# Last-batch layer norm statistics: work moved from the Pool engine to the Vector engine

A Trainium2 kernel in raw Bass, reviewed for correctness before it was run.

## The reference

~~~python
import numpy as np
import jax
import jax.numpy as jnp
def _softmax(x, axis=-1):
    return jax.nn.softmax(x, axis=axis)
def _gelu(x):
    return jax.nn.gelu(x, approximate=True)
def _silu(x):
    return jax.nn.silu(x)
def _sigmoid(x):
    return jax.nn.sigmoid(x)
def _layernorm(x, axis=-1, eps=1e-05):
    m = jnp.mean(x, axis=axis, keepdims=True)
    v = jnp.var(x, axis=axis, keepdims=True)
    return (x - m) / jnp.sqrt(v + eps)
def _scatter_add(tgt, idx, src, axis=0):
    return tgt.at[idx].add(src)
def _segment_sum(src, seg, n):
    return jax.ops.segment_sum(src, seg, n)
kernel_name = 'mk_sandwich_d1_jaxref_r4_2e9ffb'
def setup_inputs(seed: int=0):
    np.random.seed(seed)
    _w = jnp.asarray
    def _L0_attn_setup():
        import math
        import jax, jax.numpy as jnp
        import numpy as np
        N_HEADS = 16
        D_EMBED = 256
        key = jax.random.key(seed)
        ks = jax.random.split(key, 5)
        b, l, d = (2, 512, D_EMBED)
        return {'x': jax.random.normal(ks[0], (b, l, d), dtype=jnp.float32), 'w_in': jax.random.normal(ks[1], (3 * d, d), dtype=jnp.float32) * 0.02, 'b_in': jax.random.normal(ks[2], (3 * d,), dtype=jnp.float32) * 0.02, 'w_out': jax.random.normal(ks[3], (d, d), dtype=jnp.float32) * 0.02, 'b_out': jax.random.normal(ks[4], (d,), dtype=jnp.float32) * 0.02}
    _L0_attn_in = _L0_attn_setup()
    def _L0_ffn_setup():
        import jax, jax.numpy as jnp
        import numpy as np
        B, S, D, F, E, R = (4, 512, 256, 1024, 8, 4)
        key = jax.random.key(seed)
        ks = jax.random.split(key, 8)
        s_in = 1.0 / np.sqrt(D)
        s_ff = 1.0 / np.sqrt(F)
        return {'hidden_states': jax.random.normal(ks[0], (B, S, D), jnp.float32), 'gate_W': jax.random.normal(ks[1], (E, D), jnp.float32) * s_in, 'gate_b': jnp.zeros((E,), jnp.float32), 'wi_W': jax.random.normal(ks[2], (F, D), jnp.float32) * s_in, 'wi_b': jnp.zeros((F,), jnp.float32), 'wo_W': jax.random.normal(ks[3], (D, F), jnp.float32) * s_ff, 'wo_b': jnp.zeros((D,), jnp.float32), 'lora_A': jax.random.normal(ks[4], (E, R, D), jnp.float32) * s_in, 'lora_B': jax.random.normal(ks[5], (E, F, R), jnp.float32) * 0.02}
    _L0_ffn_in = _L0_ffn_setup()
    _d = {'L0_attn_x': _L0_attn_in['x'], 'L0_attn_w_in': _L0_attn_in['w_in'], 'L0_attn_b_in': _L0_attn_in['b_in'], 'L0_attn_w_out': _L0_attn_in['w_out'], 'L0_attn_b_out': _L0_attn_in['b_out'], 'L0_ffn_gate_W': _L0_ffn_in['gate_W'], 'L0_ffn_gate_b': _L0_ffn_in['gate_b'], 'L0_ffn_wi_W': _L0_ffn_in['wi_W'], 'L0_ffn_wi_b': _L0_ffn_in['wi_b'], 'L0_ffn_wo_W': _L0_ffn_in['wo_W'], 'L0_ffn_wo_b': _L0_ffn_in['wo_b'], 'L0_ffn_lora_A': _L0_ffn_in['lora_A'], 'L0_ffn_lora_B': _L0_ffn_in['lora_B']}
    _x0 = _d['L0_attn_x']
    _d['L0_attn_x'] = jax.random.normal(jax.random.fold_in(jax.random.key(seed), 1), (8, 512, 256), dtype=_x0.dtype)
    del _x0
    return _d
def reference(L0_attn_x, L0_attn_w_in, L0_attn_b_in, L0_attn_w_out, L0_attn_b_out, L0_ffn_gate_W, L0_ffn_gate_b, L0_ffn_wi_W, L0_ffn_wi_b, L0_ffn_wo_W, L0_ffn_wo_b, L0_ffn_lora_A, L0_ffn_lora_B):
    def _L0_attn_ref(x, w_in, b_in, w_out, b_out):
        import math
        import jax, jax.numpy as jnp
        import numpy as np
        N_HEADS = 16
        D_EMBED = 256
        b, l, d = x.shape
        h = N_HEADS
        scale = 1.0 / math.sqrt(d // h)
        x_proj = (x @ w_in.T + b_in).reshape(b, l, h, -1)
        q, k, v = jnp.split(x_proj, 3, axis=-1)
        att = jnp.einsum('blhd,bmhd->blmh', q, k) * scale
        att = jax.nn.softmax(att, axis=2)
        opt = jnp.einsum('blmh,blhd->blhd', att, v).reshape(b, l, d)
        return opt @ w_out.T + b_out
    def _L0_ffn_ref(hidden_states, gate_W, gate_b, wi_W, wi_b, wo_W, wo_b, lora_A, lora_B):
        import jax, jax.numpy as jnp
        import numpy as np
        B, S, D, F, E, R = (4, 512, 256, 1024, 8, 4)
        x = hidden_states
        logits = jnp.einsum('bsd,ed->bse', x, gate_W) + gate_b
        top1 = jnp.argmax(jax.nn.softmax(logits, axis=-1), axis=-1)
        base = jnp.einsum('bsd,fd->bsf', x, wi_W) + wi_b
        out = jnp.zeros_like(x)
        for i in range(lora_A.shape[0]):
            lora = jnp.einsum('bsr,fr->bsf', jnp.einsum('bsd,rd->bsr', x, lora_A[i]), lora_B[i])
            inter = jax.nn.relu(base + lora)
            expert_out = jnp.einsum('bsf,df->bsd', inter, wo_W) + wo_b
            mask = (top1 == i).astype(x.dtype)[..., None]
            out = out + mask * expert_out
        return out
    x = L0_attn_x
    x = x + _layernorm(_L0_attn_ref(_layernorm(x, axis=-1), L0_attn_w_in, L0_attn_b_in, L0_attn_w_out, L0_attn_b_out), axis=-1)
    x = x + _layernorm(_L0_ffn_ref(_layernorm(x, axis=-1), L0_ffn_gate_W, L0_ffn_gate_b, L0_ffn_wi_W, L0_ffn_wi_b, L0_ffn_wo_W, L0_ffn_wo_b, L0_ffn_lora_A, L0_ffn_lora_B), axis=-1)
    return x
_drawn_inputs = setup_inputs
def setup_inputs(seed=0):
    import zlib
    import numpy as np
    out = dict(_drawn_inputs(seed))
    spreads = {'L0_ffn_gate_b': (0.0, 0.1), 'L0_ffn_wi_b': (0.0, 0.1), 'L0_ffn_wo_b': (0.0, 0.1)}
    factors = {}
    for name, (base, spread) in spreads.items():
        noise = np.random.default_rng([zlib.crc32(name.encode()), seed]).standard_normal(out[name].shape)
        drawn = base * np.exp(spread * noise) if base else spread * noise
        out[name] = jnp.asarray(drawn.astype(out[name].dtype))
    for name, factor in factors.items():
        out[name] = (out[name] * factor).astype(out[name].dtype)
    return out
~~~

## The kernel before

This version passed the check below.

Parts that the change does not touch are left out, as marked.

~~~python
from contextlib import ExitStack
import numpy as np
import concourse.bass as bass
from concourse import mybir
F32 = mybir.dt.float32
F32R = mybir.dt.float32r
ALU = mybir.AluOpType
ACT = mybir.ActivationFunctionType
AX_X = mybir.AxisListType.X
B, L, D, H, F, E, R = 8, 512, 256, 16, 1024, 8, 4
NT = L // 128
EPS = 1e-5
QK = (0, 2, 1, 3)
PIECES = 3
XB = 5
PAIRS = 32
IDLE, FULL = (25, 6, 4), (5, 20, 26, 31, 36, 38, 42, 46, 60, 68, 72, 75, 77, 81, 86, 87, 94, 95, 97, 100, 102, 103,
                           104, 105, 109, 110, 112, 116, 121, 126)
NS = 5
GATE_STEPS, MASK_STEPS = 10, 4
CONSTS, LATE = 11, 23
ALL, HALVES = (0, 1, 2, 3), ((0, 1), (2, 3))
def flat(ap):
    return ap.rearrange("p a b -> p (a b)")
def sandwich(nc, x, wqk, wv, bqk, wout, wgate, wi, lora, wib, wo, bfree, bg, ident, out):
    with ExitStack() as ctx:
        def sb(name, shape, dt=F32):
            return ctx.enter_context(nc.sbuf_tensor(name, shape, dt))
        def sem(name):
            return ctx.enter_context(nc.semaphore(name))
        ps = [ctx.enter_context(nc.psum_tensor(f"ps{i}", [128, 512], F32)) for i in range(NS)]
        pu = [ctx.enter_context(nc.psum_tensor(f"pu{i}", [128, 512], F32)) for i in range(8 - NS)]
# ... lines 33 to 56 left out
        ones_r = sb("ones_r", [128, 128], F32R)
        halves = sb("halves", [128, NT])
        w8 = sb("w8", [128, NT, E])
        nmax = sb("nmax", [128, 8])
# ... lines 61 to 63 left out
        st6 = [sb(f"st6_{i}", [128, NT, 6]) for i in range(3)]
        mv = [sb(f"mv_{i}", [128, NT, 2]) for i in range(3)]
        nmr = [sb(f"nmr_{i}", [128, 3, NT]) for i in range(3)]
        gs = sb("gs", [128, NT, 40])
        g8 = sb("g8", [128, 6, NT, E])
# ... lines 69 to 101 left out
        f2_tile_ps, y2_tile_here, tile_stored = sem("f2_tile_ps"), sem("y2_tile_here"), sem("tile_stored")
        stats = [sem(f"stats{i}") for i in range(4)]
        rstd = [sem(f"rstd{i}") for i in range(4)]
        normed = [sem(f"normed{i}") for i in range(4)]
        added = [None, sem("added1"), None, sem("added3")]
        v_whole, y2_whole = sem("v_whole"), sem("y2_whole")
        logits_here, gated, gate_exped, masked = (sem(n) for n in ("logits_here", "gated", "gate_exped", "masked"))
# ... lines 109 to 111 left out
        def stage(b, i):
            buf = y2 if i % 2 else xn if b == B - 2 else y
            return flat(buf[:]).rearrange("p (f l) -> p f l", f=2)
        def place(g):
# ... lines 116 to 120 left out
        def cols(h):
            return slice(256 * h, 256 * h + 256)
        def parts(bank):
            return bank[:].rearrange("p (c l) -> p c l", c=2)
# ... lines 125 to 133 left out
        def tensor(e):
            turn = [0]
            def take(unit, signal, value):
                while turn[0] % len(banks) in filling:
                    turn[0] += 1
                i = turn[0] % len(banks)
                turn[0] += 1
                if i in held:
# ... lines 142 to 145 left out
            def three(out_, lT, r, chunks, first, last):
                for n, c in enumerate(chunks):
                    for j, (a, b_) in enumerate(((0, 0), (0, 1), (1, 0))):
                        p = e.matmul(out_, lT(a, c), r(b_, c), start=first and n == 0 and j == 0,
                                     stop=last and n == len(chunks) - 1 and j == 2)
                return p
            def run_idle(bank, n):
# ... lines 153 to 157 left out
            def score(i):
# ... lines 159 to 162 left out
                if i in (0, 8):
                    e.wait_ge(first_stacked[c][0], 64)
                    e.wait_ge(first_stacked[c][1], 64)
                elif i % 16 == 0 or b_last(g) and i % 8 == 0:
                    e.wait_ge(stacked[piece % PIECES], pieces_at(piece))
                if i >= NS:
                    e.wait_ge(exped, i - NS + 1)
                if 4 <= i < 4 * PAIRS + 4 and i - 4 not in FULL:
                    run_idle(ps[i % NS], 1)
                st = stack[:, piece % PIECES]
                e.matmul(ps[i % NS][:], st[:, 1 - p, c, t * 128:(t + 1) * 128], st[:, 2, c, :], start=True,
                         stop=True).then_inc(scored, 1)
            def gates(out_, yt):
# ... lines 176 to 178 left out
                return e.matmul(out_[0:80], wg_r[:, 1, :], yt(0, 1), start=False, stop=True)
            def transposes(bank, src, c):
                for t in range(NT):
                    p = e.transpose(bank[:, t * 128:(t + 1) * 128], src[:, t, c * 128:(c + 1) * 128], id_s[:])
                return p
            def x_t(b, c):
# ... lines 185 to 195 left out
            def value(b, t):
                if here(b):
                    u, k = divmod(t, 2)
                    if k == 0:
                        filling.add(take(("v", b, u), v_here, 2 * b + u + 1))
                    o = bank_of["v", b, u][:, k * 256:(k + 1) * 256]
                    p = three(o, lambda a, c: xnT[:, a, c, t * 128:(t + 1) * 128], lambda a, c: wv_r[:, a, c, :],
# ... lines 203 to 211 left out
            def project(b, t):
                if here(b):
                    u, k = divmod(t, 2)
                    if b == 0 and t == 0:
                        e.wait_ge(wout_loaded, 16)
                    if k == 0:
                        filling.add(take(("y", b, u), y_here, 2 * b + u + 1))
                        e.wait_ge(oT_here, 2 * b + (u + 1 if b == B - 1 else 2))
                    o = bank_of["y", b, u][:, k * 256:(k + 1) * 256]
                    for c in range(2):
# ... lines 222 to 251 left out
            def f1(b, f):
                if here(b):
                    left = (f1_here, 6 * b + f + 1) if f < 6 else (f1_last_low, 2 * b + f - 5)
                    bank = banks[take(("f1", b, f), *left)]
                    three(bank[:], lambda a, c: wi_r[:, a, c, f * 128:(f + 1) * 128], lambda a, c: yT[:, a, c, :],
# ... lines 257 to 262 left out
            def f2(b, t, part):
                if here(b):
                    u, k = divmod(t, 2)
                    if k == 0 and part == 0:
                        filling.add(take(("f2", b, u), y2_here, 2 * b + u + 1))
                    o = bank_of["f2", b, u][:, k * 256:(k + 1) * 256]
                    if t == 0:
# ... lines 270 to 272 left out
                    p = three(o, lambda a, f: inter[:, a, f, t * 128:(t + 1) * 128], lambda a, f: wo_r[:, a, f, :],
                              range(4 * part, 4 * part + 4), part == 0, part == 1)
                    if part and k:
                        p.then_inc(f2_ps, 1)
                        filling.clear()
            def turn_half(name, src, b, h, left, there, wait):
                bank = banks[take((name, b, h), left, 2 * b + h + 1)]
                e.wait_ge(*wait)
                for c in range(2):
                    for t in HALVES[h]:
                        n = 256 * c + 128 * (t % 2)
                        p = e.transpose(bank[:, n:n + 128], src[:, t, c * 128:(c + 1) * 128], id_s[:])
                p.then_inc(there, 1)
            def o_half(h):
# ... lines 287 to 348 left out
            def more_banks():
                for i in range(NS):
                    held[len(banks)] = (exped, 2 * PAIRS * B)
                    banks.append(ps[i])
            def slot(s):
# ... lines 354 to 406 left out
        def scalar(e):
            def exponential(i):
# ... lines 409 to 411 left out
                h = 8 * c + 2 * (piece % 4) + p
                if b >= 2 and k == 0:
                    e.wait_ge(ratioed, 2 * (b - 2) + 2)
                e.wait_ge(maxed, i + 1)
# ... lines 416 to 421 left out
            def q_k(b, m):
                if here(b):
                    if m == QK[0] and b:
                        for piece in range(max(4 * b - 4, 1), 4 * b):
                            e.wait_ge(stacked[piece % PIECES], pieces_at(piece))
# ... lines 427 to 464 left out
            def f1(b, f):
                if here(b):
# ... lines 467 to 470 left out
                    if f == 4:
                        e.wait_ge(f1_pool_low, 3 * b + 1)
                    elif f == 2 and b:
                        e.wait_ge(added[3], 4 * b)
                    e.activation(stage(b, f // 2)[:, f % 2, :], bank_of["f1", b, f][:], ACT.Relu).then_inc(f1_here, 1)
# ... lines 476 to 494 left out
            def gate_exp_half(h):
                ts = slice(2 * h, 2 * h + 2)
                e.wait_ge(gated, GATE_STEPS * (B - 1 + h) + 2)
                e.activation(g8[:, 1, ts], g8[:, 0, ts], ACT.Exp).then_inc(gate_exped, 1)
# ... lines 499 to 506 left out
            def f2(b, u):
                if here(b):
                    e.wait_ge(f2_ps, 2 * b + u + 1)
                    if b and u == 0:
                        e.wait_ge(added[3], 4 * b)
                    e.activation(flat(y2[:, 2 * u:2 * u + 2, :]), bank_of["f2", b, u][:], ACT.Copy).then_inc(y2_here, 1)
# ... lines 513 to 573 left out
        def vector(e):
# ... lines 575 to 579 left out
            def low(to, bank, high, signal):
                e.tensor_tensor(to, bank[:], high.bitcast(F32), ALU.subtract).then_inc(signal, 1)
            def x_t(b, c):
                if here(b):
                    e.wait_ge(xnT_high, 2 * b + c + 1)
                    low(xnT[:, 1, c], bank_of["xnT", b, c], xnT[:, 0, c], xnT_low)
            def q_k(b, m):
                if here(b):
                    e.wait_ge(qk_high, 4 * b + QK.index(m) + 1)
                    e.scalar_tensor_tensor(qk[:, m // 2 * 2 + 1, m % 2], bank_of["qk", b, m][:], bqk_s[:, m:m + 1],
                                           qk[:, m // 2 * 2, m % 2].bitcast(F32), ALU.add,
                                           ALU.subtract).then_inc(qk_low, 1)
            def y_t(b, c):
                if here(b):
                    e.wait_ge(yT_high, 2 * b + c + 1)
                    low(yT[:, 1, c], bank_of["yT", b, c], yT[:, 0, c], yT_low)
            def y_half(h):
                b = B - 1
                e.wait_ge(yT_high, 2 * b + h + 1)
                e.tensor_tensor(yT_last[:, 1, :, cols(h)], parts(bank_of["yT", b, h]),
                                yT_last[:, 0, :, cols(h)].bitcast(F32), ALU.subtract).then_inc(yT_low, 1)
            def f1_last(b, f):
                if here(b):
                    e.wait_ge(f1_last_high, 2 * b + f - 5)
                    e.scalar_tensor_tensor(inter[:, 1, f, :], bank_of["f1", b, f][:], 0.0,
                                           inter[:, 0, f, :].bitcast(F32), ALU.max, ALU.subtract).then_inc(f1_last_low, 1)
            def f1_half(h, i):
                fs = slice(2 * i, 2 * i + 2)
                e.wait_ge(f1_high, 4 * h + i + 1)
                e.scalar_tensor_tensor(inter[:, 1, fs, cols(h)], parts(bank_of["f1", B - 1, h, i]), 0.0,
                                       inter[:, 0, fs, cols(h)].bitcast(F32), ALU.max, ALU.subtract).then_inc(f1_low, 1)
            def tile_stats(i, n, src, t):
                e.bn_stats(st6[n][:, t, :], src[:, t, :]).then_inc(stats[i], 1)
            def whole_stats(i, n, b, ts):
                e.wait_ge(stats[i], 8 * b + 2 * ts[0] + len(ts))
                for t in ts:
                    e.bn_aggr(mv[n][:, t, :], st6[n][:, t, :]).then_inc(stats[i], 1)
            def x_stats(b):
                if here(b):
                    e.wait_ge(x_loaded[b % XB], 16 * (b // XB + (b % XB > 0)))
                    if b:
                        e.wait_ge(normed[0], 4 * b)
                    for t in ALL:
                        tile_stats(0, 0, xb[:, b % XB], t)
                    whole_stats(0, 0, b, ALL)
            def project(b, u):
                if here(b):
                    e.wait_ge(y_ps, 2 * b + u + 1)
                    n = b - 1 if b < B - 1 else b - 2
                    if n >= 0:
                        e.wait_ge(f1_pool_low, 3 * n + 3)
                    if b == 0:
                        e.wait_ge(bf_loaded, 16)
                    e.tensor_tensor(y[:, 2 * u:2 * u + 2, :], parts(bank_of["y", b, u]),
                                    bf[:, 1, :].unsqueeze(1).to_broadcast([128, 2, D]), ALU.add).then_inc(y_here, 1)
            def y_stats(b, ts=ALL):
                if here(b):
                    for t in ts:
                        if t % 2 == 0:
                            e.wait_ge(y_here, 2 * b + t // 2 + 1)
                        tile_stats(1, 1, y, t)
                    whole_stats(1, 1, b, ts)
            def sum_stats(b, ts=ALL):
                if here(b):
                    for t in ts:
                        e.wait_ge(added[1], 4 * b + t + 1)
                        tile_stats(2, 1, xb[:, b % XB], t)
                    whole_stats(2, 1, b, ts)
            def y2_stats(b, ts=ALL):
                if here(b):
                    for t in ts:
                        if t % 2 == 0:
                            e.wait_ge(y2_whole, 4 * b + 2 * (t // 2) + 2)
# ... lines 653 to 664 left out
            def ratio_half(h):
                b, ts = B - 1, slice(2 * h, 2 * h + 2)
                e.wait_ge(exped, 2 * PAIRS * b + PAIRS * (h + 1))
                e.wait_ge(scaled, 4 * b)
# ... lines 669 to 671 left out
            def wide(i, ts):
                return g1[:, i, ts].unsqueeze(2).to_broadcast([128, ts.stop - ts.start, E])
            def gate_1(b, h=0, ts=slice(0, NT)):
                if here(b):
                    n = GATE_STEPS * (b + h)
# ... lines 677 to 679 left out
                    e.wait_ge(gated, n + 1)
                    e.tensor_tensor(g8[:, 0, ts], lg, wide(0, ts), ALU.subtract).then_inc(gated, 1)
            def gate_2(b, h=0, ts=slice(0, NT)):
                if here(b):
                    n = GATE_STEPS * (b + h)
                    e.wait_ge(gate_exped, b + h + 1)
                    e.tensor_reduce(g1[:, 1, ts], g8[:, 1, ts], AX_X, ALU.add).then_inc(gated, 1)
                    e.wait_ge(gated, n + 3)
                    e.reciprocal(g1[:, 2, ts], g1[:, 1, ts]).then_inc(gated, 1)
                    e.wait_ge(gated, n + 4)
                    e.tensor_tensor(g8[:, 2, ts], g8[:, 1, ts], wide(2, ts), ALU.mult).then_inc(gated, 1)
                    e.wait_ge(gated, n + 5)
                    e.tensor_reduce(g1[:, 3, ts], g8[:, 2, ts], AX_X, ALU.max).then_inc(gated, 1)
                    e.wait_ge(gated, n + 6)
                    e.tensor_tensor(g8[:, 3, ts], g8[:, 2, ts], wide(3, ts), ALU.is_equal).then_inc(gated, 1)
            def gate_3(b, h=0, ts=slice(0, NT)):
                if here(b):
                    n = GATE_STEPS * (b + h)
                    e.wait_ge(gated, n + 7)
                    e.tensor_tensor(g8[:, 4, ts], g8[:, 3, ts], w8[:, ts], ALU.mult).then_inc(gated, 1)
                    e.wait_ge(gated, n + 8)
                    e.tensor_reduce(g1[:, 4, ts], g8[:, 4, ts], AX_X, ALU.max).then_inc(gated, 1)
                    e.wait_ge(gated, n + 9)
                    if b:
                        e.wait_ge(masked, MASK_STEPS * b)
                    e.tensor_tensor(g8[:, 5, ts], g8[:, 4, ts], wide(4, ts), ALU.is_equal).then_inc(gated, 1)
            def gate_half(step, h):
                (gate_1, gate_2, gate_3)[step - 1](B - 1, h, slice(2 * h, 2 * h + 2))
            def last_stats(t):
                if t == 0:
                    e.wait_ge(added[3], 4 * (B - 1))
                e.wait_ge(f2_tile_ps, t + 1)
                e.tensor_tensor(y2[:, t, :], bank_of["f2", B - 1, t][:, 0:256], bf[:, 2, :],
                                ALU.add).then_inc(y2_tile_here, 1)
                e.wait_ge(y2_tile_here, t + 1)
                tile_stats(3, 2, y2, t)
                whole_stats(3, 2, B - 1, (t,))
            def norm(i, n, dst, src, b, ts):
                e.wait_ge(rstd[i], (6 if i in (1, 2) else 3) * b + 3 + 3 * (ts[0] // len(ts)))
                for t in ts:
                    e.tensor_scalar(dst[:, t, :], src[:, t, :], nmr[n][:, 0, t:t + 1], nmr[n][:, 2, t:t + 1], ALU.add,
                                    ALU.mult).then_inc(normed[i], 1)
            def add(i, src, b, ts):
                e.wait_ge(normed[i], 4 * b + ts[-1] + 1)
                for t in ts:
                    e.tensor_tensor(xb[:, b % XB, t, :], xb[:, b % XB, t, :], src[:, t, :], ALU.add).then_inc(added[i], 1)
            for t in ALL:
                e.wait_ge(x0_loaded[t], 16)
                tile_stats(0, 0, xb[:, 0], t)
            whole_stats(0, 0, 0, ALL)
            e.wait_ge(stats[0], 8)
            e.tensor_scalar(nmr[0][:, 1, :], mv[0][:, :, 1], EPS, None, ALU.add).then_inc(rstd[0], 2)
            e.wait_ge(rstd[0], 3)
            for t in ALL:
                e.tensor_scalar(xn[:, t, :], xb[:, 0, t, :], mv[0][:, t, 0:1], nmr[0][:, 2, t:t + 1], ALU.subtract,
                                ALU.mult).then_inc(normed[0], 1)
            e.wait_ge(bqk_loaded, 16)
            e.tensor_scalar(bqk_s[:, 0:2], bqk_s[:, 0:2], 0.25, None, ALU.mult).then_inc(qk_split, 1)
            for i, (lo, hi, k) in enumerate(((0, 256, 0.25), (256, 512, 1.0))):
                e.wait_ge(wqk_high, i + 1)
                e.scalar_tensor_tensor(wqk_r[:, 1, :, lo:hi], wqk_st[:, :, lo:hi], k,
                                       wqk_r[:, 0, :, lo:hi].bitcast(F32), ALU.mult, ALU.subtract).then_inc(qk_split, 1)
            x_t(0, 0), x_t(0, 1)
            e.wait_ge(v_split, 1)
            e.tensor_tensor(wv_r[:, 1], wv_st, wv_r[:, 0].bitcast(F32), ALU.subtract).then_inc(v_split, 1)
            q_k(0, 0), q_k(0, 2), q_k(0, 1), q_k(0, 3)
            x_stats(1)
            maximum(0), maximum(1)
            def slot(s):
                maximum(2 * PAIRS * b + s + 2)
            b = 0
            slot(0), slot(1), slot(2), slot(3), slot(4), slot(5), slot(6), slot(7), slot(8), slot(9), slot(10)
            slot(11), slot(12), slot(13), slot(14), slot(15), slot(16), x_t(b + 1, 0), x_t(b + 1, 1), slot(17)
            slot(18), slot(19), slot(20), slot(21), slot(22), slot(23), slot(24), slot(25), slot(26), slot(27)
            slot(28), slot(29), slot(30), slot(31), q_k(b + 1, 0), q_k(b + 1, 2), slot(32), slot(33), slot(34)
            slot(35), slot(36), slot(37), slot(38), q_k(b + 1, 1), slot(39), slot(40), slot(41), slot(42), slot(43)
# ... lines 756 to 778 left out
                slot(35), slot(36), slot(37), slot(38), q_k(b + 1, 0), slot(39), slot(40), slot(41), slot(42)
                q_k(b + 1, 2), gate_1(b - 1), slot(43), gate_2(b - 1), slot(44), gate_3(b - 1), slot(45), slot(46)
                q_k(b + 1, 1), y2_stats(b - 2, HALVES[1]), slot(47), slot(48), q_k(b + 1, 3), slot(49), slot(50)
                slot(51), slot(52), slot(53), slot(54), slot(55), slot(56), slot(57), slot(58), slot(59), slot(60)
                slot(61), slot(62), slot(63)
            b = B - 1
            ratio(b - 1), ratio_whole(b - 1), slot(0), slot(1), slot(2), slot(3), f1_last(b - 2, 6), slot(4)
            slot(5), slot(6), slot(7), slot(8), f1_last(b - 2, 7), slot(9), project(b - 1, 0)
            y_stats(b - 1, HALVES[0]), slot(10), project(b - 1, 1), slot(11), slot(12), y_stats(b - 1, HALVES[1])
            slot(13), slot(14), slot(15), sum_stats(b - 1, HALVES[0]), slot(16), slot(17), slot(18), slot(19)
            slot(20), slot(21), sum_stats(b - 1, HALVES[1]), slot(22), slot(23), slot(24), slot(25), slot(26)
            slot(27), slot(28), slot(29), y_t(b - 1, 0), y_t(b - 1, 1), y2_stats(b - 2, HALVES[0]), slot(30)
            ratio_half(0), slot(31), slot(32), slot(33), slot(34), gate_1(b - 1), slot(35), gate_2(b - 1)
            gate_3(b - 1), slot(36), y2_stats(b - 2, HALVES[1]), slot(37), slot(38), slot(39), slot(40), slot(41)
            slot(42), slot(43), project(b, 0), slot(44), slot(45), y_stats(b, HALVES[0]), slot(46), slot(47)
            slot(48), slot(49), slot(50), slot(51), slot(52), sum_stats(b, HALVES[0]), slot(53), slot(54), slot(55)
            slot(56), slot(57), slot(58), slot(59), slot(60), slot(61), ratio_half(1), f1_last(b - 1, 6)
            f1_last(b - 1, 7), project(b, 1), y_stats(b, HALVES[1]), y_half(0), norm(1, 1, y, y, b, HALVES[1])
            add(1, y, b, HALVES[1]), sum_stats(b, HALVES[1]), gate_half(1, 0), gate_half(2, 0)
            norm(2, 1, y, xb[:, b % XB], b, HALVES[1]), gate_half(3, 0), y_half(1), gate_half(1, 1), gate_half(2, 1)
            gate_half(3, 1), f1_half(0, 0), f1_half(0, 1), f1_half(0, 2), f1_half(0, 3), y2_stats(b - 1, HALVES[0])
            y2_stats(b - 1, HALVES[1]), f1_half(1, 0), f1_half(1, 1), f1_half(1, 2), f1_half(1, 3), last_stats(0)
            last_stats(1), norm(3, 2, y2, y2, b, (0,)), norm(3, 2, y2, y2, b, (1,)), last_stats(2), last_stats(3)
            norm(3, 2, y2, y2, b, (2,)), add(3, y2, b, (0,)), add(3, y2, b, (1,)), add(3, y2, b, (2,))
            norm(3, 2, y2, y2, b, (3,)), add(3, y2, b, (3,))
        def pool(e):
            def spread(i, n, b, ts=ALL):
                s = slice(ts[0], ts[-1] + 1)
                k = (6 if i in (1, 2) else 3) * b + 3 * (ts[0] // len(ts))
                e.wait_ge(stats[i], 8 * b + 2 * ts[-1] + 2)
                e.tensor_scalar(nmr[n][:, 0, s], mv[n][:, s, 0], -1.0, None, ALU.mult).then_inc(rstd[i], 1)
                e.tensor_scalar(nmr[n][:, 1, s], mv[n][:, s, 1], EPS, None, ALU.add).then_inc(rstd[i], 1)
                e.wait_ge(rstd[i], k + 2)
                e.tensor_tensor(nmr[n][:, 2, s], nmr[n][:, 1, s], halves[:, s], ALU.pow).then_inc(rstd[i], 1)
                return k + 3
            def norm(i, n, dst, src, b, ts=ALL):
                e.wait_ge(rstd[i], spread(i, n, b, ts))
                for t in ts:
                    e.tensor_scalar(dst[:, t, :], src[:, t, :], nmr[n][:, 0, t:t + 1], nmr[n][:, 2, t:t + 1], ALU.add,
                                    ALU.mult).then_inc(normed[i], 1)
            def add(i, src, b, ts=ALL):
                e.wait_ge(normed[i], 4 * b + ts[-1] + 1)
                for t in ts:
                    e.tensor_tensor(xb[:, b % XB, t, :], xb[:, b % XB, t, :], src[:, t, :], ALU.add).then_inc(added[i], 1)
            def mask(b, h=0, ts=slice(0, NT)):
                if here(b):
                    n, nt = MASK_STEPS * (b + h), ts.stop - ts.start
                    mlf = ml[:, ts].rearrange("p t e r -> p t (e r)")
                    e.wait_ge(gated, GATE_STEPS * (b + h) + GATE_STEPS)
                    e.tensor_tensor(ml[:, ts], gs[:, ts, 8:40].rearrange("p t (e r) -> p t e r", e=E),
                                    g8[:, 5, ts].unsqueeze(3).to_broadcast([128, nt, E, R]), ALU.mult).then_inc(masked, 1)
                    e.wait_ge(masked, n + 1)
                    e.tensor_copy(mh[:, ts], mlf).then_inc(masked, 1)
                    if b:
                        e.wait_ge(lt_ps, b)
                    e.wait_ge(masked, n + 2)
                    e.tensor_copy(ms[:, ts, 0:64].rearrange("p t (k r) -> p t k r", k=2),
                                  mh[:, ts].bitcast(F32).unsqueeze(2).to_broadcast([128, nt, 2, 32])).then_inc(masked, 1)
                    e.tensor_tensor(ms[:, ts, 64:96], mlf, mh[:, ts].bitcast(F32), ALU.subtract).then_inc(masked, 1)
            def mask_half(h):
                mask(B - 1, h, slice(2 * h, 2 * h + 2))
            def x_norm(b):
                if here(b):
                    if b:
                        e.wait_ge(xnT_ps, 2 * b)
                    norm(0, 0, xn, xb[:, b % XB], b)
            def scale_tiles(b, ts):
                for t in ts:
                    vt = vo[:, b % 2, t, :].rearrange("p (h d) -> p h d", h=H)
                    e.tensor_tensor(vt, vt, sone[:, t, :].unsqueeze(2).to_broadcast([128, H, 16]),
                                    ALU.mult).then_inc(scaled, 1)
# ... lines 850 to 859 left out
            def v_bias(b):
                e.wait_ge(v_here, 2 * b + 2)
                for t in ALL:
                    e.tensor_tensor(vo[:, b % 2, t, :], vo[:, b % 2, t, :], bf[:, 0, :], ALU.add).then_inc(v_whole, 1)
            def y2_bias(b, u):
                if here(b):
                    e.wait_ge(y2_here, 2 * b + u + 1)
                    for t in HALVES[u]:
                        e.tensor_tensor(y2[:, t, :], y2[:, t, :], bf[:, 2, :], ALU.add).then_inc(y2_whole, 1)
            def f1_lows(b, part, i):
                if here(b):
# ... lines 871 to 875 left out
                    e.tensor_tensor(inter[:, 1, f:f + 2, :], whole, high.bitcast(F32),
                                    ALU.subtract).then_inc(f1_pool_low, 1)
            def y_norm(b, ts):
                if here(b):
                    norm(1, 1, y, y, b, ts), add(1, y, b, ts)
            def sum_norm(b, ts):
                if here(b):
                    norm(2, 1, y, xb[:, b % XB], b, ts)
            def y2_norm(b):
                if here(b):
                    norm(3, 2, y2, y2, b), add(3, y2, b)
            def half(i):
                return slice(512 * i, 512 * i + 512)
            def late_halves(n, parts, loaded, value):
                e.wait_ge(loaded, value)
                for to, whole in parts:
                    e.tensor_copy(to[:, 0], whole).then_inc(late, 1)
                for i, (to, whole) in enumerate(parts):
                    e.wait_ge(late, n + i + 1)
                    e.tensor_tensor(to[:, 1], whole, to[:, 0].bitcast(F32), ALU.subtract).then_inc(late, 1)
            e.memset(ones_r[:].bitcast(F32), 1.0).then_inc(const_set, 1)
            e.memset(halves[:], -0.5).then_inc(const_set, 1)
            for i in range(E):
                e.memset(w8[:, :, i:i + 1], float(E - i)).then_inc(const_set, 1)
# ... lines 900 to 902 left out
            e.wait_ge(const_set, CONSTS)
            e.wait_ge(rstd[0], 2)
            e.tensor_tensor(nmr[0][:, 2, :], nmr[0][:, 1, :], halves[:], ALU.pow).then_inc(rstd[0], 1)
            e.wait_ge(normed[0], 4)
            first_piece(e, 0, 1)
            first_piece(e, 1, 1)
            x_norm(1)
            late_halves(0, [(wi_r[:, :, 0, half(i)], wi_st[:, half(i)]) for i in range(2)], wi_loaded, 16)
            late_halves(4, [(wo_r[:, :, 2 * i:2 * i + 2], wo_st[:, 2 * i:2 * i + 2]) for i in range(4)], wo_loaded, 16)
            late_halves(12, [(wi_r[:, :, 1, half(i)], wi_st[:, half(i)]) for i in range(2)], wi_loaded, 32)
            late_halves(16, [(wg_r[:].rearrange("p c (a m) -> p a c m", a=2), wg_s[:])], wg_loaded, 16)
            e.wait_ge(lora_loaded, 32)
            e.wait_ge(late, 18)
            for i in range(2):
                e.tensor_copy(lb_r[:, half(i)], lst[:, half(i)]).then_inc(late, 1)
            e.wait_ge(late, 20)
            e.tensor_tensor(rl, lst[96:97], lb_r[96:97].bitcast(F32), ALU.subtract).then_inc(late, 1)
            e.wait_ge(late, 21)
            e.tensor_tensor(lb_r[32:64], lst[32:64], lb_r[32:64].bitcast(F32), ALU.subtract).then_inc(late, 1)
            e.wait_ge(id_loaded, 16)
            e.wait_ge(late, 22)
            e.tensor_tensor(fold[:], id_s[0:80, 0:40], id_s[0:80, 40:80], ALU.add).then_inc(late, 1)
            e.wait_ge(late, LATE)
            e.wait_ge(bf_loaded, 16)
            v_bias(0)
            b = 1
            scale(b - 1), x_norm(b + 1), v_bias(b), y_norm(b - 1, HALVES[0]), y_norm(b - 1, HALVES[1])
            sum_norm(b - 1, HALVES[0]), sum_norm(b - 1, HALVES[1]), mask(b - 1), f1_lows(b - 1, 0, 0)
            f1_lows(b - 1, 0, 1)
            for b in range(2, B - 1):
                scale(b - 1), f1_lows(b - 2, 1, 0), x_norm(b + 1), y_norm(b - 1, HALVES[0])
                y_norm(b - 1, HALVES[1]), sum_norm(b - 1, HALVES[0]), sum_norm(b - 1, HALVES[1]), y2_bias(b - 2, 0)
                v_bias(b), y2_bias(b - 2, 1), mask(b - 1), y2_norm(b - 2), f1_lows(b - 1, 0, 0)
                f1_lows(b - 1, 0, 1)
            b = B - 1
            scale(b - 1), f1_lows(b - 2, 1, 0), y_norm(b - 1, HALVES[0]), y_norm(b - 1, HALVES[1])
            sum_norm(b - 1, HALVES[0]), sum_norm(b - 1, HALVES[1]), y2_bias(b - 2, 0), v_bias(b), scale_half(0)
            y2_bias(b - 2, 1), mask(b - 1), y2_norm(b - 2), y_norm(b, HALVES[0]), f1_lows(b - 1, 0, 0)
            f1_lows(b - 1, 0, 1), f1_lows(b - 1, 1, 0), scale_half(1), sum_norm(b, HALVES[0])
            spread(1, 1, b, HALVES[1]), spread(2, 1, b, HALVES[1]), y2_bias(b - 1, 0), mask_half(0), mask_half(1)
            y2_bias(b - 1, 1), y2_norm(b - 1), spread(3, 2, b, (0,)), spread(3, 2, b, (1,)), spread(3, 2, b, (2,))
            spread(3, 2, b, (3,))
        def sync(e):
            def load_x(b):
                if here(b):
                    if b >= XB:
                        e.wait_ge(stored[b % XB], 16 * (b // XB))
                    e.dma_start(xb[:, b % XB], x[b].rearrange("(t p) d -> p t d", p=128)).then_inc(x_loaded[b % XB], 16)
            def stacks(b, j):
                if here(b):
                    piece = 4 * b + j
                    ring = piece % PIECES
                    e.wait_ge(qk_low, 4 * b + 4)
                    if j >= PIECES and b == B - 1:
                        e.wait_ge(scored, 2 * PAIRS * b + (8 if j == PIECES else 40))
                    elif piece >= PIECES:
                        e.wait_ge(scored, 16 * (piece - PIECES) + 16)
                    for p in range(2):
                        for t in range(4):
                            qa, ka, s = t // 2, 2 + t % 2, 2 * (j % 4) + p
                            dst = stack[64 * p + t:64 * p + 64:4, ring, 1 - p:3:1 + p].rearrange(
                                "p q c l -> p q (c l)")
                            src = qk[s:128:8, qa:ka + 1:ka - qa].rearrange("p q c l -> p q (c l)")
                            e.dma_start(dst.bitcast(F32), src.bitcast(F32)).then_inc(stacked[ring], 16)
            def store(b):
                if here(b):
                    e.wait_ge(added[3], 4 * b + 4)
                    e.dma_start(out[b].rearrange("(t p) d -> p t d", p=128), xb[:, b % XB]).then_inc(stored[b % XB], 16)
            for t in ALL:
                e.dma_start(xb[:, 0, t], x[0, t * 128:(t + 1) * 128, :]).then_inc(x0_loaded[t], 16)
            e.wait_ge(wqk_loaded, 16)
            e.wait_ge(x0_loaded[NT - 1], 16)
            e.dma_start(wv_st, wv).then_inc(wv_loaded, 16)
            load_x(1)
            e.dma_start(wo_st, wo).then_inc(wo_loaded, 16)
            e.dma_start(wi_st, wi[:, 0, :]).then_inc(wi_loaded, 16)
            e.dma_start(wg_s[:], wgate).then_inc(wg_loaded, 16)
# ... lines 980 to 1008 left out
            for i in range(XB):
                e.wait_ge(stored[i], 16 * len(range(i, B - 1, XB)))
            e.wait_ge(tile_stored, 64)
        block = ctx.enter_context(nc.Block())
# ... lines 1013 to 1027 left out
def kernel(L0_attn_x, L0_attn_w_in, L0_attn_b_in, L0_attn_w_out, L0_attn_b_out, L0_ffn_gate_W, L0_ffn_gate_b,
# ... lines 1029 to 1052 left out
    biases = np.stack([bv, arr(L0_attn_b_out), arr(L0_ffn_wo_b)])
    bfree = np.broadcast_to(biases[None], (128, 3, D))
    bg = np.concatenate([arr(L0_ffn_gate_b), np.zeros(40 + E * R, np.float32)])[:, None]
    ins = {"x": arr(L0_attn_x), "wqk": wqk, "wv": wv, "bqk": bqk, "wout": wout, "wgate": wgate, "wi": wi,
           "lora": lora, "wib": wib, "wo": wo, "bfree": bfree, "bg": bg, "ident": np.eye(128, dtype=np.float32)}
    nc = bacc.Bacc("TRN2", target_bir_lowering=False, num_devices=1)
    arrays, aps = {}, []
    for name, a in ins.items():
        a = np.ascontiguousarray(a)
        arrays["in_" + name] = a
        aps.append(nc.dram_tensor("in_" + name, a.shape, mybir.dt.from_np(a.dtype), kind="ExternalInput").ap())
    aps.append(nc.dram_tensor("out_y", (B, L, D), F32, kind="ExternalOutput").ap())
# ... lines 1065 to 1068 left out
~~~

## The change

In the last batch, the chain from `bn_aggr` to the normalisation crosses between Vector and Pool, and Pool spends three instructions on it. The change has Vector write the variance plus `EPS` straight after `bn_aggr`. It also has Vector subtract the mean directly from `mv`, so the negated mean is no longer needed. Pool keeps only the `pow`, in a new helper `power`, and the `rstd` totals stay at three per group because Vector adds two and Pool adds one.

~~~diff
--- before.py
+++ after.py
@@ -613,8 +613,12 @@
             def whole_stats(i, n, b, ts):
                 e.wait_ge(stats[i], 8 * b + 2 * ts[0] + len(ts))
                 for t in ts:
                     e.bn_aggr(mv[n][:, t, :], st6[n][:, t, :]).then_inc(stats[i], 1)
+                if b == B - 1 and (i == 3 or i in (1, 2) and ts == HALVES[1]):
+                    s = slice(ts[0], ts[-1] + 1)
+                    e.wait_ge(stats[i], 8 * b + 2 * ts[-1] + 2)
+                    e.tensor_scalar(nmr[n][:, 1, s], mv[n][:, s, 1], EPS, None, ALU.add).then_inc(rstd[i], 2)
             def x_stats(b):
                 if here(b):
                     e.wait_ge(x_loaded[b % XB], 16 * (b // XB + (b % XB > 0)))
                     if b:
@@ -716,9 +720,9 @@
                 whole_stats(3, 2, B - 1, (t,))
             def norm(i, n, dst, src, b, ts):
                 e.wait_ge(rstd[i], (6 if i in (1, 2) else 3) * b + 3 + 3 * (ts[0] // len(ts)))
                 for t in ts:
-                    e.tensor_scalar(dst[:, t, :], src[:, t, :], nmr[n][:, 0, t:t + 1], nmr[n][:, 2, t:t + 1], ALU.add,
+                    e.tensor_scalar(dst[:, t, :], src[:, t, :], mv[n][:, t, 0:1], nmr[n][:, 2, t:t + 1], ALU.subtract,
                                     ALU.mult).then_inc(normed[i], 1)
             def add(i, src, b, ts):
                 e.wait_ge(normed[i], 4 * b + ts[-1] + 1)
                 for t in ts:
@@ -810,8 +814,12 @@
                 e.tensor_scalar(nmr[n][:, 1, s], mv[n][:, s, 1], EPS, None, ALU.add).then_inc(rstd[i], 1)
                 e.wait_ge(rstd[i], k + 2)
                 e.tensor_tensor(nmr[n][:, 2, s], nmr[n][:, 1, s], halves[:, s], ALU.pow).then_inc(rstd[i], 1)
                 return k + 3
+            def power(i, n, b, ts):
+                s = slice(ts[0], ts[-1] + 1)
+                e.wait_ge(rstd[i], (6 if i in (1, 2) else 3) * b + 3 * (ts[0] // len(ts)) + 2)
+                e.tensor_tensor(nmr[n][:, 2, s], nmr[n][:, 1, s], halves[:, s], ALU.pow).then_inc(rstd[i], 1)
             def norm(i, n, dst, src, b, ts=ALL):
                 e.wait_ge(rstd[i], spread(i, n, b, ts))
                 for t in ts:
                     e.tensor_scalar(dst[:, t, :], src[:, t, :], nmr[n][:, 0, t:t + 1], nmr[n][:, 2, t:t + 1], ALU.add,
@@ -938,11 +946,11 @@
             scale(b - 1), f1_lows(b - 2, 1, 0), y_norm(b - 1, HALVES[0]), y_norm(b - 1, HALVES[1])
             sum_norm(b - 1, HALVES[0]), sum_norm(b - 1, HALVES[1]), y2_bias(b - 2, 0), v_bias(b), scale_half(0)
             y2_bias(b - 2, 1), mask(b - 1), y2_norm(b - 2), y_norm(b, HALVES[0]), f1_lows(b - 1, 0, 0)
             f1_lows(b - 1, 0, 1), f1_lows(b - 1, 1, 0), scale_half(1), sum_norm(b, HALVES[0])
-            spread(1, 1, b, HALVES[1]), spread(2, 1, b, HALVES[1]), y2_bias(b - 1, 0), mask_half(0), mask_half(1)
-            y2_bias(b - 1, 1), y2_norm(b - 1), spread(3, 2, b, (0,)), spread(3, 2, b, (1,)), spread(3, 2, b, (2,))
-            spread(3, 2, b, (3,))
+            power(1, 1, b, HALVES[1]), power(2, 1, b, HALVES[1]), y2_bias(b - 1, 0), mask_half(0), mask_half(1)
+            y2_bias(b - 1, 1), y2_norm(b - 1), power(3, 2, b, (0,)), power(3, 2, b, (1,)), power(3, 2, b, (2,))
+            power(3, 2, b, (3,))
         def sync(e):
             def load_x(b):
                 if here(b):
                     if b >= XB:
~~~

## The check

The check is the build for the chip, then a run in the instruction-level simulator with its race detector on. The run must end, and the outputs must be finite and agree with the reference within bounds. The ways it can end:

A. it passes
B. a data race: two accesses to the same memory (SBUF, PSUM or DRAM) that nothing orders, a PSUM bank conflict among them
C. a semaphore race: a wait that different increments can meet, or an increment or clear that is not ordered with a wait and can change what the wait sees
D. deadlock or hang: instructions wait on each other for ever, whether the build finds the cycle, the simulator stops, or the run times out
E. NaN or inf turns up in an output or on the way
F. wrong values: finite, but they differ from the reference by more than the check allows
G. a read of memory that was never written or still holds another tile's data, or an access out of bounds
H. the build refuses the kernel: no space, an operand or instruction that the hardware rules do not allow, or a check of the builder such as low-precision accumulation
I. the chip stops the program with an error

## The review, before the run

The guard in `whole_stats` selects batch 7 only: `i == 3`, or `i` 1 or 2 with `HALVES[1]`. Those are six groups, and Pool has six matching `power` calls in the places of the old `spread` calls. Totals per group remain 3.

**rstd[1], second half.** With b = 7 the base is 42, and Pool's first half brings it to 45. Vector's +2 gives 47, which `power` awaits (42+3+2). Pool's +1 gives 48, which `norm` awaits. Vector cannot add early, because `sum_stats(b, HALVES[0])` has already waited on `added[1]`, which Pool raises after its first-half norm. Safe.

**rstd[2], second half.** The numbers are the same. Before `sum_stats(b, HALVES[1])`, Vector has passed `y_half(0)`, whose `yT_high` wait should depend on Pool's first-half `normed[2]` (the transpose code is not shown). Safe on that reading.

**Sharing of mv[1] and nmr[1] between i = 1 and i = 2.** `norm(1, ...)` now reads `mv[1][:, t, 0:1]`, which `sum_stats` later overwrites. `sum_stats` waits on `added[1]`, after `add` waited on `normed[1]`, so the read is finished. `power(2, ...)` writes `nmr[1][:, 2, 2:4]` only after Vector's later +2. First-half columns 0:2 are disjoint from 2:4. Safe.

**stats waits.** For `HALVES[1]` the new wait is 8b+8, reached after two `bn_aggr`. For a single tile it is 8b+2t+2. Both are exact, and they order the same-engine read of `mv`.

**rstd[3], entry.** `last_stats(0)` waits `added[3]` at 28, so Pool's `y2_norm(6)` is over and `rstd[3]` is 21. Old readers of `nmr[2]` and `mv[2]` are finished.

**rstd[3], four tiles.** This is the doubtful place. Vector's order is `last_stats(0), last_stats(1), norm(3, 2, y2, y2, b, (0,))`. Each `last_stats` now ends in `.then_inc(rstd[i], 2)`.
- After tile 0 the semaphore is 23, which releases `power` for tile 0.
- Vector does not wait for that `power`. It goes on to tile 1, whose only outside gate is `f2_tile_ps`, and adds 2 more.
- With Pool's +1 still outstanding, the value is 25.
- `norm` for tile 0 waits for 21+3 = 24. So 25 meets it with no contribution from Pool.

The wait was meant for Pool's `pow`, but Vector's own second +2 can satisfy it. The two increments come from different engines and nothing orders them. The norm then reads `nmr[2][:, 2, 0:1]` with no ordering after the Pool write.

Tile 2 repeats this. After tiles 0 and 1 the count is 27, and `last_stats(2), last_stats(3)` take it to 31. `norm` for tile 2 waits for 30, so it too can pass without `power` for tile 2.

Tiles 1 and 3 are exact: 27 = 21+4+2 and 33 = 27+4+2 need every increment. Pool's own waits are also exact or already covered: 23, 26, 29 and 32. In the old code Pool alone made all three increments, in order, so running ahead on Vector was harmless.

In simulated time Pool's one-column `pow` probably finishes while Vector waits for tile 1's matmuls, so the values may well be right. The ordering is still missing, and the race detector is part of the check. The semaphore ambiguity should show at the wait, before or instead of the memory race on `nmr[2]`.

**Other checks.**
- Deadlock: none. Every wait is reachable, and running ahead only satisfies waits sooner.
- Operands: `mv[n][:, t, 0:1]` with `ALU.subtract, ALU.mult` is the form already used for the first `xn`. Both pointer scalars are fp32.
- Numerics: (x − mean)·rstd equals the previous formula.
- Uninitialised data: `nmr[n][:, 0]` is no longer written for these groups and no longer read by Vector's `norm`. `nmr[2]` holds batch 6 values, so an early read gives a stale finite value, not NaN.

Least trust: the `rstd[3]` wait in Vector's `norm` for tiles 0 and 2.

A 0.11, B 0.19, C 0.64, D 0.01, E 0.01, F 0.02, G 0.01, H 0.01, I 0.00

Forecast: C

## The result

The version failed with a semaphore race.

~~~text
SemaphoreRace: DVE (I-7037) waits for semaphore $184 rstd3 >= 24, which can be met by Pool (I-7903) (incremented it to 24) and also by DVE (I-7035) (incremented it to 26): on hardware the wait may pass after either.
~~~

## The repair

A later version passed the same check. Against the failing version:

~~~diff
--- before.py
+++ after.py
@@ -97,18 +97,19 @@
         xnT_high, qk_high, yT_high, f1_high = (sem(n + "_high") for n in ("xnT", "qk", "yT", "f1"))
         xnT_low, qk_low, yT_low, f1_low = (sem(n + "_low") for n in ("xnT", "qk", "yT", "f1"))
         f1_here, f1_pool_high, f1_pool_low = sem("f1_here"), sem("f1_pool_high"), sem("f1_pool_low")
         f1_last_high, f1_last_low = sem("f1_last_high"), sem("f1_last_low")
         v_here, oT_here, y_here, gT_here, lt_here, y2_here = (sem(n + "_here") for n in ("v", "oT", "y", "gT", "lt", "y2"))
         f2_tile_ps, y2_tile_here, tile_stored = sem("f2_tile_ps"), sem("y2_tile_here"), sem("tile_stored")
         stats = [sem(f"stats{i}") for i in range(4)]
         rstd = [sem(f"rstd{i}") for i in range(4)]
         normed = [sem(f"normed{i}") for i in range(4)]
+        widened = [None] + [sem(f"widened{i}") for i in range(1, 4)]
         added = [None, sem("added1"), None, sem("added3")]
         v_whole, y2_whole = sem("v_whole"), sem("y2_whole")
         logits_here, gated, gate_exped, masked = (sem(n) for n in ("logits_here", "gated", "gate_exped", "masked"))
         bank_of, held, banks, filling = {}, {}, list(pu), set()
         def here(b):
             return 0 <= b < B
         def stage(b, i):
             buf = y2 if i % 2 else xn if b == B - 2 else y
             return flat(buf[:]).rearrange("p (f l) -> p f l", f=2)
@@ -611,19 +612,19 @@
             def tile_stats(i, n, src, t):
                 e.bn_stats(st6[n][:, t, :], src[:, t, :]).then_inc(stats[i], 1)
             def whole_stats(i, n, b, ts):
                 e.wait_ge(stats[i], 8 * b + 2 * ts[0] + len(ts))
                 for t in ts:
                     e.bn_aggr(mv[n][:, t, :], st6[n][:, t, :]).then_inc(stats[i], 1)
                 if b == B - 1 and (i == 3 or i in (1, 2) and ts == HALVES[1]):
                     s = slice(ts[0], ts[-1] + 1)
                     e.wait_ge(stats[i], 8 * b + 2 * ts[-1] + 2)
-                    e.tensor_scalar(nmr[n][:, 1, s], mv[n][:, s, 1], EPS, None, ALU.add).then_inc(rstd[i], 2)
+                    e.tensor_scalar(nmr[n][:, 1, s], mv[n][:, s, 1], EPS, None, ALU.add).then_inc(widened[i], 1)
             def x_stats(b):
                 if here(b):
                     e.wait_ge(x_loaded[b % XB], 16 * (b // XB + (b % XB > 0)))
                     if b:
                         e.wait_ge(normed[0], 4 * b)
                     for t in ALL:
                         tile_stats(0, 0, xb[:, b % XB], t)
                     whole_stats(0, 0, b, ALL)
             def project(b, u):
@@ -811,20 +812,20 @@
                 k = (6 if i in (1, 2) else 3) * b + 3 * (ts[0] // len(ts))
                 e.wait_ge(stats[i], 8 * b + 2 * ts[-1] + 2)
                 e.tensor_scalar(nmr[n][:, 0, s], mv[n][:, s, 0], -1.0, None, ALU.mult).then_inc(rstd[i], 1)
                 e.tensor_scalar(nmr[n][:, 1, s], mv[n][:, s, 1], EPS, None, ALU.add).then_inc(rstd[i], 1)
                 e.wait_ge(rstd[i], k + 2)
                 e.tensor_tensor(nmr[n][:, 2, s], nmr[n][:, 1, s], halves[:, s], ALU.pow).then_inc(rstd[i], 1)
                 return k + 3
             def power(i, n, b, ts):
                 s = slice(ts[0], ts[-1] + 1)
-                e.wait_ge(rstd[i], (6 if i in (1, 2) else 3) * b + 3 * (ts[0] // len(ts)) + 2)
-                e.tensor_tensor(nmr[n][:, 2, s], nmr[n][:, 1, s], halves[:, s], ALU.pow).then_inc(rstd[i], 1)
+                e.wait_ge(widened[i], ts[0] + 1 if i == 3 else 1)
+                e.tensor_tensor(nmr[n][:, 2, s], nmr[n][:, 1, s], halves[:, s], ALU.pow).then_inc(rstd[i], 3)
             def norm(i, n, dst, src, b, ts=ALL):
                 e.wait_ge(rstd[i], spread(i, n, b, ts))
                 for t in ts:
                     e.tensor_scalar(dst[:, t, :], src[:, t, :], nmr[n][:, 0, t:t + 1], nmr[n][:, 2, t:t + 1], ALU.add,
                                     ALU.mult).then_inc(normed[i], 1)
             def add(i, src, b, ts=ALL):
                 e.wait_ge(normed[i], 4 * b + ts[-1] + 1)
                 for t in ts:
                     e.tensor_tensor(xb[:, b % XB, t, :], xb[:, b % XB, t, :], src[:, t, :], ALU.add).then_inc(added[i], 1)
~~~

## Which parts matter

Each of these was run through the same check:

- only the part of the repair at lines 106 to 106 (from `added = [None, sem("added1"), None, sem("added3")]`) of the failing version: failed with a semaphore race, as before
- the repair without its part at lines 620 to 620 (from `e.tensor_scalar(nmr[n][:, 1, s], mv[n][:, s, 1], EPS, None, ALU.add).t`) of the failing version: deadlocked ("DeadlockException: Deadlock detected! / simulate(): machine quiescent with 50 timeline(s) still parked — deadlock: /   core 0 I-3355: parked on DeviceAcquire { device: Engine { engine: PE, component: WAIT_STAGE }, role: OTHER, parts: DeviceParts { mask: 65535, mode: 0 } }")
- the repair without its part at lines 820 to 821 (from `e.wait_ge(rstd[i], (6 if i in (1, 2) else 3) * b + 3 * (ts[0] // len(t`) of the failing version: deadlocked ("DeadlockException: Deadlock detected! / simulate(): machine quiescent with 60 timeline(s) still parked — deadlock: /   core 0 I-3355: parked on DeviceAcquire { device: Engine { engine: PE, component: WAIT_STAGE }, role: OTHER, parts: DeviceParts { mask: 65535, mode: 0 } }")

## Why

The fault is in the accounting of `rstd[3]` in the last batch. After the change two engines add to it: Vector adds 2 at the end of each `whole_stats` (`.then_inc(rstd[i], 2)`), and Pool adds 1 in each `power`. A threshold on the sum shows that a given increment has arrived only if the other increments that can be made by then cannot reach it without that one.

**The count, with `B - 1` = 7.** Seven earlier batches leave `rstd[3]` at 3·7 = 21. Vector cannot start the last batch's tiles earlier, because `last_stats(0)` waits `e.wait_ge(added[3], 4 * (B - 1))`. Vector's order is `last_stats(0)`, `last_stats(1)`, then `norm(3, 2, y2, y2, b, (0,))`. That norm waits for 3·7 + 3 + 0 = 24, the value in the message.

- Tile 0's Vector add gives 23 and releases Pool's first `power(3, ...)`.
- Pool's `pow` adds 1.
- Vector's tile 1 add contributes 2. Nothing makes it wait for Pool's `pow`.

In the run Pool came first: 23, then 24 by Pool (I-7903), then 26 by DVE. I-7035 is therefore tile 1's add and I-7037 is at tile 0's norm. In the other order the value goes 23, 25, and the wait for 24 passes without the `pow`. The norm reads `nmr[n][:, 2, t:t + 1]`, which only that `pow` writes for this batch. The tool reports that either increment can meet the wait.

By the same arithmetic tile 2 is exposed: from 27, two Vector adds give 31, and its norm waits for 30. Tiles 1 and 3 wait for 27 and 33, which need every increment. The groups on `rstd[1]` and `rstd[2]` have one Vector add after 45, so 48 also needs Pool. The tool printed only the one finding, so these other counts rest on the code; that Vector's add on `rstd[2]` comes after 45 rests, as in the review, on transpose code that is not shown.

**The repair.** Vector's add now signals `widened[i]` by 1. Pool's `power` waits on `widened[i]` and adds 3 to `rstd[i]`. In these last-batch groups only Pool raises `rstd[i]`, in program order, so 24, 27, 30 and 33 each mean that a particular `pow` has finished. `widened[3]` is raised only by Vector, and Pool waits for 1, 2, 3 and 4. This is a cure: the norm is ordered after the `pow`, and the `pow` after the add. The total per group stays 3, so `norm`'s wait is unchanged.

**The part runs.** The declaration of `widened` alone failed with a semaphore race as before; it changes no ordering. The other two pieces are needed together.

- Without the Vector line, nothing raises `widened`. Pool's first `power`, on `i` = 1, waits for 1 for ever. Further on in Vector's code `norm(1, 1, y, y, b, HALVES[1])` needs 48 on `rstd[1]`, which can reach only 47.
- Without the Pool lines, that same first `power` waits for 47 on `rstd[1]`, which stays at 45 because Vector now signals `widened[1]`. Vector's norm again lacks its 48.

Both runs deadlocked. The tool names a parked PE instruction, so this placement of Pool and Vector comes from the code.

The new subtraction from `mv` in Vector's `norm` has nothing to do with the fault and survives in the passing version. By the counts, and for `i` = 2 on that reading of the code not shown, `i` = 1 and 2 did not need the new semaphores; a repair of `i` = 3 alone was not run. Whether the checker would also have reported tile 2 is not settled.

## On a chip

It could do harm on a chip: the architecture overview of the Trainium skill says that engines run in parallel and synchronise only through semaphores, so Vector may add 2 for tile 1 before Pool's `pow` for tile 0 lands. The norm could then read a leftover finite value in `nmr[2]` and spoil those output rows without an error. In the simulated run Pool came first, and nothing shown tells how often the other order would occur on hardware.

## The review in hindsight

The review was right. The deciding step was to write Vector's call order next to the counts instead of checking only the total per group: "Vector does not wait for that `power`. It goes on to tile 1", and then "25 meets it with no contribution from Pool".

Its opening remark that "Totals per group remain 3" was true but would not have found the fault. It went on to ask, for each wait, whether the threshold can be reached without Pool. That separated tiles 0 and 2 from tiles 1 and 3, and `rstd[3]` from `rstd[1]` and `rstd[2]`.

It also expected Pool to be in time in the simulation and still chose the semaphore race over wrong values. The message fits: Pool brought the value to 24 and Vector later to 26. The review's 25 is the opposite order, which the tool says cannot be excluded. It ranked the semaphore finding ahead of the memory race on `nmr[2]`, and the semaphore finding is what was reported.

## What to carry to other kernels

When a change moves some of a semaphore's increments to another engine, an unchanged total is not enough. For each wait, add up the most that all the other increments can contribute, the waiting engine's own included, with each engine running as far ahead in its own program order as its waits allow, and check that the threshold is still out of reach without the increment the wait is meant for. If it is not, give each direction of the handshake its own semaphore with one incrementing engine, and change the signalling side and the waiting side together: each of the two left out alone deadlocked here.
